# A change to a kernel

A Trainium2 kernel in raw Bass. Each change is traced through the code before it is run; then its result is given, and at the end why.

## The inputs

From the reference program:

~~~python
kernel_name = 'mk_decoder_preln_d1_seqx_r8_b2b85b'
~~~

The reference program's inputs, by name, type and shape:

~~~text
x: float32 [32, 56, 256]
ctx_2048: float32 [32, 1500, 256]
mask_BxS2_ik0: int32 [32, 1500]
L0_attn_W_kvd: float32 [256, 64]
L0_attn_b_kvd: float32 [64]
L0_attn_W_ku: float32 [64, 2048]
L0_attn_b_ku: float32 [2048]
L0_attn_W_vu: float32 [64, 2048]
L0_attn_b_vu: float32 [2048]
L0_attn_W_kr: float32 [64, 1024]
L0_attn_b_kr: float32 [1024]
L0_attn_W_qd: float32 [256, 192]
L0_attn_b_qd: float32 [192]
L0_attn_W_qu: float32 [192, 2048]
L0_attn_b_qu: float32 [2048]
L0_attn_W_qr: float32 [192, 1024]
L0_attn_b_qr: float32 [1024]
L0_attn_W_o: float32 [2048, 256]
L0_attn_b_o: float32 [256]
L0_xattn_Wq: float32 [256, 256]
L0_xattn_bq: float32 [256]
L0_xattn_Wk: float32 [256, 256]
L0_xattn_bk: float32 [256]
L0_xattn_Wv: float32 [256, 256]
L0_xattn_bv: float32 [256]
L0_xattn_Wo: float32 [256, 256]
L0_xattn_bo: float32 [256]
L0_xattn_ln_gamma: float32 [256]
L0_xattn_ln_beta: float32 [256]
L0_xattn_residual_scale: float32 []
L0_ffn_w_gating: float32 [2, 256, 1024]
L0_ffn_w_linear: float32 [1024, 256]
~~~

## The kernel

This version passes the check below. Parts that the changes do not touch are left out, as marked.

~~~python
from contextlib import ExitStack
import numpy as np
import concourse.bass as bass
from concourse import mybir
F32 = mybir.dt.float32
F32R = mybir.dt.float32r
BF16 = mybir.dt.bfloat16
FP8 = mybir.dt.float8e4
I32 = mybir.dt.int32
ACT = mybir.ActivationFunctionType
ALU = mybir.AluOpType
AX_X = mybir.AxisListType.X
P = 128
B, S, H = 32, 56, 256
KT = H // P
PAIRS = B // 2
T = 2 * S
SUP = 4
PPS = PAIRS // SUP
N = PPS * T
NH = 16
HD, RD, KVC, QC = 128, 64, 64, 192
HR = RD // 2
A_SCALE = 1.0 / float(np.sqrt(HD + RD))
QUADS = NH // 4
PPR = 2
ROUNDS = PAIRS // PPR
NR = PPR * T
UNITS = PPR * QUADS
EPS = 1e-5
CL = 1500
TK = 125
TILES = CL // TK
CHUNKS = 3
CK = CL // CHUNKS
TPC = CK // TK
XD = H // NH
HPT = P // XD
QW = HPT * S
PR = 4
MADE = 5
CLIP = 50.0
E_HI, E_LO = float(np.exp(np.float64(CLIP))), float(np.exp(np.float64(-CLIP)))
RS_MAX = 0.3
# ... lines 45 to 52 stand in the diff
    with ExitStack() as ctx:
        banks = ctx.enter_context(nc.psum_tensor("banks", [P, 8, 512], F32))
        bank = [banks[:, i, :] for i in range(8)]
        X = ctx.enter_context(nc.sbuf_tensor("X", [T, PAIRS, H], F32))
        ident = ctx.enter_context(nc.sbuf_tensor("ident", [P, P], F32))
        MV2 = ctx.enter_context(nc.sbuf_tensor("MV2", [T, PAIRS, 2], F32))
        latent_attention(nc, d, (bank, X, (MV2,), ident, banks))
        MV3 = ctx.enter_context(nc.sbuf_tensor("MV3", [T, PAIRS, 2], F32))
        WG8 = ctx.enter_context(nc.sbuf_tensor("WG8", [P, 2 * KT * F], BF16))
        WL8 = ctx.enter_context(nc.sbuf_tensor("WL8", [P, FT * H], BF16))
        mem = (bank, X, (MV2, MV3, WG8, WL8), ident, banks)
        cross_attention(nc, d, mem)
        feed_forward(nc, d, mem, out)
def tools(nc, stack, tag):
    def sb(name, shape, dt=F32):
        return stack.enter_context(nc.sbuf_tensor(f"{tag}_{name}", shape, dt))
    def sem(name):
        return stack.enter_context(nc.semaphore(f"{tag}_{name}"))
    return sb, sem
def norm_buffers(sb, sem, name):
    return dict(
        stats=sb(f"{name}_stats", [T, PAIRS, 6]), mv=sb(f"{name}_mv", [T, PAIRS, 2]),
        var=sb(f"{name}_var", [T, PAIRS]), sd=sb(f"{name}_sd", [T, PAIRS]), rstd=sb(f"{name}_rstd", [T, PAIRS]),
        stats_done=sem(f"{name}_stats_done"), aggregated=sem(f"{name}_aggregated"),
        var_ready=sem(f"{name}_var_ready"), sd_ready=sem(f"{name}_sd_ready"), rstd_ready=sem(f"{name}_rstd_ready"),
    )
def norm_vector(nc, dve, n, rows):
    for g in range(PAIRS):
        nc.vector.bn_stats(n["stats"][:, g, :], rows[:, g, :]).then_inc(n["stats_done"], 1)
    for g in range(PAIRS):
        dve.wait_ge(n["stats_done"], g + 1)
        nc.vector.bn_aggr(n["mv"][:, g, :], n["stats"][:, g, :]).then_inc(n["aggregated"], 1)
    dve.wait_ge(n["aggregated"], PAIRS)
    norm_scales(nc, dve, n)
def norm_scales(nc, dve, n):
    nc.vector.tensor_scalar(n["var"][:, :], n["mv"][:, :, 1], EPS, None, ALU.add).then_inc(n["var_ready"], 1)
    dve.wait_ge(n["sd_ready"], 1)
    nc.vector.reciprocal(n["rstd"][:, :], n["sd"][:, :]).then_inc(n["rstd_ready"], 1)
    dve.wait_ge(n["rstd_ready"], 1)
def norm_scalar(nc, act, n):
    act.wait_ge(n["var_ready"], 1)
    nc.scalar.activation(n["sd"][:, :], n["var"][:, :], ACT.Sqrt).then_inc(n["sd_ready"], 1)
def normalize(nc, n, out, rows, g):
    return nc.vector.tensor_scalar(out, rows[:, g, :], n["mv"][:, g, 0:1], n["rstd"][:, g:g + 1],
                                   ALU.subtract, ALU.mult)
def transpose_rows(nc, pe, XN, ident, bank, xn_ready, bank_read, turned):
    n = 0
    for s in range(SUP):
        pe.wait_ge(xn_ready, PPS * (s + 1))
        for kt in range(KT):
            if n >= 4:
                pe.wait_ge(bank_read, n - 3)
            for p in range(PPS):
                mm = nc.tensor.transpose(bank[n % 4][:, p * T:(p + 1) * T],
                                         XN[:, s * PPS + p, kt * P:(kt + 1) * P], ident[0:T, 0:T])
            mm.then_inc(turned, 1)
            n += 1
def transpose_copies(nc, act, XT, bank, bank_read, turned):
    for n in range(SUP * KT):
        s, kt = n // KT, n % KT
        act.wait_ge(turned, n + 1)
        nc.scalar.activation(XT[:, kt, s * N:(s + 1) * N], bank[n % 4][:, 0:N], ACT.Copy).then_inc(bank_read, 1)
def latent_attention(nc, d, mem):
    bank, X, ffm, ident, banks = mem
    with ExitStack() as stack:
        sb, sem = tools(nc, stack, "la")
# ... lines 119 to 124 left out
        WKR = [sb(f"WKR{part}", [P, NH * RD], F32R) for part in ("high", "low")]
        AqS = [[sb(f"AqS{i}{part}", [P, NH * RD], F32R) for i in range(2)] for part in ("high", "low")]
        WKS = [sb(f"WKS{part}", [P, NH * RD], F32R) for part in ("high", "low")]
# ... lines 128 to 139 left out
def fold_weights(nc, d, mem, la):
    bank, X, ffm, ident, banks = mem
    XT, WD, bD, Aq, AqS, U, BQ, CC, WKR, WKS, BKR, BQS, BKS, WVO, OB, COS, SIN, MASK = la
    ATTN_LOADS = 16
    with ExitStack() as stack:
        sb, sem = tools(nc, stack, "fw")
# ... lines 146 to 156 left out
        XN = sb("XN", [T, PAIRS, H])
# ... lines 158 to 163 left out
        zeroed, ones_ready, prod_ready, bvb_ready = sem("zeroed"), sem("ones_ready"), sem("prod_ready"), sem("bvb_ready")
        xn_ready, turned, bank_read = sem("xn_ready"), sem("turned"), sem("bank_read")
# ... lines 166 to 168 left out
        def swap_halves(copy, part):
            for half in range(2):
                cols = [slice(b * RD + (1 - half) * HR, b * RD + (2 - half) * HR) for b in range(2)]
                for i in range(2):
                    dst = AqS[part][i][:, :].rearrange("p (k b a r) -> p k b a r", b=2, a=2, r=HR)
                    for b in range(2):
                        copy(dst[:, :, b, half, :], Aq[part][i][:, b::2, cols[b]])
                dst, src = (t[part][:, :].rearrange("p (h a r) -> p h a r", a=2, r=HR) for t in (WKS, WKR))
                last = copy(dst[:, :, half, :], src[:, :, 1 - half, :])
            last.then_inc(swapped_ready, 1)
        with nc.Block() as block:
            @block.sync
            def _(sp):
                sp.dma_start(X[:, :, :], d["x"].rearrange("(g t) h -> t g h", t=T)).then_inc(x_in, 16)
                sp.dma_start(ident[:, :], d["ident"]).then_inc(ident_in, 16)
# ... lines 184 to 209 left out
            @block.gpsimd
            def _(pool):
                nc.gpsimd.memset(AW[1][:, :, :], 0.0).then_inc(zeroed, 1)
                nc.gpsimd.memset(U[1][:, :], 0.0).then_inc(zeroed, 1)
                nc.gpsimd.memset(KRW[:, :], 0.0).then_inc(zeroed, 1)
                nc.gpsimd.memset(ONES[:, :], 1.0).then_inc(ones_ready, 1)
                pool.wait_ge(qk_in, 16 * 3)
                nc.gpsimd.tensor_tensor(PROD[:, :], BQU[:, :], KUA[:, :, KVC], ALU.mult).then_inc(prod_ready, 1)
                pool.wait_ge(fold_in, 16 * 4)
                nc.gpsimd.tensor_copy(BVB[:, :, :], BVU[:, :].unsqueeze(2).to_broadcast([P, NH, T])).then_inc(bvb_ready, 1)
            @block.vector
            def _(dve):
                dve.wait_ge(x_in, 16)
                norm_vector(nc, dve, n1, X)
                for g in range(PAIRS):
                    normalize(nc, n1, XN[:, g, :], X, g).then_inc(xn_ready, 1)
                dve.wait_ge(small_done, 1)
                dve.wait_ge(attn_in, 16 * ATTN_LOADS)
                for b in range(2):
                    r, l = slice(b * RD, (b + 1) * RD), slice((1 - b) * RD, (2 - b) * RD)
                    nc.vector.tensor_copy(BQ[r, b::2], BQ2[r, :])
                    mm = nc.vector.tensor_copy(BQ[l, b::2], bank[6][l, 0:NH // 2])
                mm.then_inc(small_read, 1)
                dve.wait_ge(small_done, 2)
                nc.vector.tensor_copy(CC[:, :], bank[6][0:T, 0:NH]).then_inc(small_read, 1)
                for i in range(2):
                    dve.wait_ge(high_ready, i + 1)
                    nc.vector.tensor_tensor(Aq[1][i][:, :, :], AW[i][:, :, :], Aq[0][i][:, :, :], ALU.subtract).then_inc(low_ready, 1)
                dve.wait_ge(high_ready, 3)
                nc.vector.tensor_tensor(WKR[1][:, :], KRW[:, :], WKR[0][:, :], ALU.subtract).then_inc(low_ready, 1)
                dve.wait_ge(low_ready, 3)
                swap_halves(nc.vector.tensor_copy, 1)
                dve.wait_ge(small_done, 3)
                nc.vector.tensor_tensor(OB[:, :], bank[7][0:T, 0:H], BO[:, :], ALU.add).then_inc(small_read, 1)
            @block.scalar
            def _(act):
                norm_scalar(nc, act, n1)
                act.wait_ge(zeroed, 3)
                for j in range(QUADS):
                    for i, rows in enumerate((P, QC - P)):
                        act.wait_ge(qa_done, 2 * j + i + 1)
                        a = bank[4 + i][0:rows, 0:4 * (KVC + 1)].rearrange("p (a b n) -> p a b n", a=2, b=2)
                        for b in range(2):
                            nc.scalar.activation(by_two[i][0:rows, 2 * j:2 * j + 2, b, (1 - b) * KVC:(2 - b) * KVC], a[:, :, b, 0:KVC], ACT.Copy)
                        nc.scalar.activation(U[i][0:rows, 4 * j:4 * j + 4].rearrange("p (a b) -> p a b", b=2), a[:, :, :, KVC], ACT.Copy).then_inc(qa_read, 1)
                transpose_copies(nc, act, XT, bank, bank_read, turned)
                act.wait_ge(qa_read, 2 * QUADS)
                act.wait_ge(attn_in, 16 * ATTN_LOADS)
                for i in range(2):
                    nc.scalar.activation(Aq[0][i][:, :, :], AW[i][:, :, :], ACT.Copy).then_inc(high_ready, 1)
                nc.scalar.activation(WKR[0][:, :], KRW[:, :], ACT.Copy).then_inc(high_ready, 1)
                act.wait_ge(high_ready, 3)
                swap_halves(lambda dst, src: nc.scalar.activation(dst, src, ACT.Copy), 0)
                for i in range(NH // 4):
                    act.wait_ge(vo_done, i + 1)
                    nc.scalar.activation(WVO[:, 2 * i:2 * i + 2, :],
                                         bank[i % 4][:, 0:2 * H].rearrange("p (a n) -> p a n", a=2), ACT.Copy).then_inc(vo_read, 1)
            @block.tensor
            def _(pe):
                pe.wait_ge(qk_in, 16 * 3)
                for j in range(QUADS):
                    for i, rows in enumerate((slice(0, P), slice(P, QC))):
                        if j:
                            pe.wait_ge(qa_read, 2 * j - 1 + i)
                        for q in range(4):
                            h = 4 * j + q
                            mm = nc.tensor.matmul(bank[4 + i][0:rows.stop - rows.start, q * (KVC + 1):(q + 1) * (KVC + 1)],
                                                  QUT[:, h, rows], KUA[:, h, :], start=True, stop=True)
# ... lines 278 to 284 left out
                pe.wait_ge(prod_ready, 1)
# ... lines 286 to 293 left out
                pe.wait_ge(bank_read, SUP * KT)
# ... lines 295 to 301 left out
def latent_loop(nc, mem, la):
    bank, X, ffm, ident, banks = mem
# ... lines 304 to 307 left out
    ROUND_TILES = 4 + PER_SLOT * UNITS
# ... lines 309 to 313 left out
    with ExitStack() as stack:
        sb, sem = tools(nc, stack, "ll")
# ... lines 316 to 361 left out
        with nc.Block() as block:
            @block.tensor
            def _(pe):
# ... lines 365 to 370 left out
                def await_bank(r, tile, first):
                    old, at = (r, tile - 4) if tile >= 4 else (r - 1, tile - 4 + ROUND_TILES)
                    if first and tile < 4:
                        return
                    if at < 2:
                        pe.wait_ge(c_read, old * 4 + at + 3)
                        pe.wait_ge(c_low, old * 2 + at + 1)
                        return
                    pe.wait_ge(tile_read, old * READS + at - 1)
                    if at in query_at:
                        pe.wait_ge(abs_ready, old * NH + query_at[at] + 1)
# ... lines 382 to 399 left out
                def tile(r, k, kind, first):
                    at = place(k, kind)
                    await_bank(r, at, first)
                    dst = bank[at % 4]
# ... lines 404 to 431 left out
                def output(u, p):
                    pe.wait_ge(z_ready, u + 1)
                    for m in range(NH // 2):
                        mm = nc.tensor.matmul(bank[O_BANK][0:T, 0:H], ZZ[p][:, m, :], WVO[:, m, :],
                                              start=(m == 0), stop=(m == NH // 2 - 1))
                    mm.then_inc(o_done, 1)
# ... lines 438 to 487 left out
            def _(act):
# ... lines 489 to 494 left out
                def turned(u, k):
                    act.wait_ge(t_done, u + 1)
                    nc.scalar.activation(PT[k % 2][:, :, :], heads(bank[T_BANK][0:T, 0:4 * T]), ACT.Copy).then_inc(pt_ready, 1)
                def latent_half(r, par, k, q):
                    h = 2 * k + q
                    rows = latent_rows(h)
                    at = place(k, q)
# ... lines 502 to 536 left out
            def _(dve):
                def cosines(r, k, kind, dst, rows, bias):
                    at = place(k, kind)
# ... lines 540 to 542 left out
                def sines(r, k, kind, dst, bias):
                    at = place(k, kind)
# ... lines 545 to 655 left out
            def _(pool):
# ... lines 657 to 660 left out
                def add_sines(dst, k, src, before):
                    for q in range(2):
# ... lines 663 to 665 left out
                        rows = rope_rows(h)
# ... lines 667 to 691 left out
def cross_attention(nc, d, mem):
    bank, X, ffm, ident, banks = mem
    with ExitStack() as stack:
        sb, sem = tools(nc, stack, "xa")
# ... lines 696 to 713 left out
def cross_queries(nc, d, mem, xa, bq, CTX, CH, CW):
    bank, X, ffm, ident, banks = mem
    WK, WV, WO, bk, bv, BO, RS, GAM, BET, QT, D4, D2, SCL, BIA = xa
    with ExitStack() as stack:
        sb, sem = tools(nc, stack, "xq")
# ... lines 719 to 734 left out
        xn_ready, turned, bank_read = sem("xn_ready"), sem("turned"), sem("bank_read")
        q_done, q_high, q_read = sem("q_done"), sem("q_high"), sem("q_read")
        mask_step, rs_step, high_ready, low_ready = sem("mask_step"), sem("rs_step"), sem("high_ready"), sem("low_ready")
        with nc.Block() as block:
            @block.sync
            def _(sp):
                for tile, name in ((WQ, "Wq"), (WK0, "Wk"), (WV0, "Wv"), (WO, "Wo")):
                    sp.dma_start(tile[:, :, :], d[name].rearrange("(k p) n -> p k n", p=P)).then_inc(w_in, 16)
                for tile, name in ((bq, "bq"), (bk, "bk"), (bv, "bv"), (BO0, "bo"), (RS0, "rs"), (D4, "diag4"), (D2, "diag2"),
                                   (GAM, "gamma"), (BET, "beta")):
                    sp.dma_start(tile[:, :], d[name]).then_inc(w_in, 16)
                sp.dma_start(MI[:, :], d["mask"]).then_inc(mask_in, 16)
                sp.dma_start(WR[:, :].rearrange("p (a n) -> p a n", a=2 * KT), d["w_gating"].rearrange("g (k p) n -> p (g k) n", p=P)).then_inc(wg_in, 16)
                sp.dma_start(WL[:, :].rearrange("p (m n) -> p m n", m=FT), d["w_linear"].rearrange("(m p) n -> p m n", p=P)).then_inc(wl_in, 16)
                sp.dma_start(CTX[:, :, :], d["ctxT"][0, :, :].rearrange("(k p) n -> p k n", p=P)).then_inc(ctx_in, 16)
                sp.wait_ge(w_in, 16 * 13)
            @block.vector
            def _(dve):
                def clamp_chunk(c):
                    src, _dst, at = chunks[c]
# ... lines 755 to 758 left out
                def finish_chunk(c):
                    _src, dst, at = chunks[c]
# ... lines 761 to 770 left out
                for n in range(SUP * KT):
                    s, m = n // KT, n % KT
                    at = slice(s * N, (s + 1) * N)
# ... lines 774 to 785 left out
            def _(pool):
                pool.wait_ge(mask_in, 16)
                nc.gpsimd.tensor_copy(MF[:, :], MI[:, :]).then_inc(mask_step, 1)
                pool.wait_ge(mask_step, 1)
                nc.gpsimd.tensor_scalar(AT[:, :], MF[:, :], 0.5, None, ALU.is_gt).then_inc(mask_step, 1)
                pool.wait_ge(mask_step, 2)
                nc.gpsimd.tensor_scalar(SCL[:, :], AT[:, :], 1.0 / float(np.sqrt(XD)), None, ALU.mult).then_inc(mask_step, 1)
                nc.gpsimd.tensor_scalar(BIA[:, :], AT[:, :], CLIP, -CLIP, ALU.mult, ALU.add).then_inc(mask_step, 1)
                for i, (parts, whole) in enumerate(((WK, WK0), (WV, WV0))):
                    pool.wait_ge(high_ready, i + 1)
                    nc.gpsimd.tensor_tensor(parts[1][:, :, :], whole[:, :, :], parts[0][:, :, :], ALU.subtract).then_inc(low_ready, 1)
                for c in range(len(chunks)):
                    pool.wait_ge(wq_clamped, c + 1)
                    nc.gpsimd.tensor_tensor(CF[c][:, :], HF[c][:, :], CF[c][:, :], ALU.subtract).then_inc(wq_rest, 1)
                for i in range(MADE):
                    pool.wait_ge(ctx_high, i + 1)
                    nc.gpsimd.tensor_tensor(context_piece(CW, i), context_piece(CTX, i), context_piece(CH, i), ALU.subtract)
            @block.scalar
            def _(act):
                def half_chunk(c):
                    src, _dst, at = chunks[c]
                    act.wait_ge(wg_in if src is WR else wl_in, 16)
                    nc.scalar.activation(HF[c][:, :], src[:, at], ACT.Copy, scale=0.5, saturate=False).then_inc(wq_half, 1)
                norm_scalar(nc, act, n2)
                transpose_copies(nc, act, XT, bank, bank_read, turned)
                act.wait_ge(w_in, 16 * 13)
                for parts, whole in ((WK, WK0), (WV, WV0)):
                    nc.scalar.activation(parts[0][:, :, :], whole[:, :, :], ACT.Copy).then_inc(high_ready, 1)
                for n in range(SUP * KT):
                    s, m = n // KT, n % KT
                    act.wait_ge(q_done, n + 1)
                    nc.scalar.activation(QT[0][:, m, s * N:(s + 1) * N], bank[4 + n % 4][:, 0:N], ACT.Identity,
                                         bias=bq[:, m:m + 1]).then_inc(q_high, 1)
                    if n >= WSTART:
                        half_chunk(n - WSTART)
                for c in range(SUP * KT - WSTART, len(chunks)):
                    half_chunk(c)
                act.wait_ge(ctx_in, 16)
                for i in range(MADE):
                    nc.scalar.activation(context_piece(CH, i), context_piece(CTX, i), ACT.Copy).then_inc(ctx_high, 1)
            @block.tensor
            def _(pe):
                transpose_rows(nc, pe, XN, ident, bank, xn_ready, bank_read, turned)
                pe.wait_ge(w_in, 16 * 13)
                for n in range(SUP * KT):
                    s, m = n // KT, n % KT
                    pe.wait_ge(bank_read, KT * (s + 1))
                    if n >= 4:
                        pe.wait_ge(q_read, n - 3)
                    for kt in range(KT):
                        mm = nc.tensor.matmul(bank[4 + n % 4][:, 0:N], WQ[:, kt, m * P:(m + 1) * P], XT[:, kt, s * N:(s + 1) * N],
                                              start=(kt == 0), stop=(kt == KT - 1))
                    mm.then_inc(q_done, 1)
def cross_loop(nc, d, mem, xa, CTX, CH, CW):
    bank, X, ffm, ident, banks = mem
# ... lines 841 to 847 left out
    with ExitStack() as stack:
        sb, sem = tools(nc, stack, "xl")
# ... lines 850 to 865 left out
        _MV2, MV3, _WG8, _WL8 = ffm
# ... lines 867 to 892 left out
        with nc.Block() as block:
            @block.sync
            def _(sp):
                def pair(g, first, last):
                    for k in range(2 * CHUNKS):
                        q = CHUNKS + k
                        c = q % CHUNKS
                        if last and q >= 2 * CHUNKS:
                            continue
                        if not first or KT * (q - CHUNKS + 1) > C_AHEAD:
                            sp.wait_ge(ctx_low, g * 2 * STEPS + KT * (q - CHUNKS + 1) - C_AHEAD)
                        src = d["ctxT"][bass.ds(g * 2 + q // CHUNKS, 1), :, c * CK:(c + 1) * CK].rearrange("b (k p) n -> p (b k) n", p=P)
                        sp.dma_start(CTX[:, :, c * CK:(c + 1) * CK], src).then_inc(ctx_in[c], 16)
                pairs(sp, pair)
            @block.gpsimd
            def _(pool):
                nc.gpsimd.memset(ONES[:, :], 1.0).then_inc(ones_ready, 1)
                pool.wait_ge(ones_ready, 1)
                def add_delta(g, step):
                    if step == 0:
                        pool.wait_ge(dn_ready, g + 1)
                        nc.gpsimd.tensor_tensor(DL[:, :], DL[:, :], GAM[:, :], ALU.mult).then_inc(affine, 1)
                    elif step == 1:
                        pool.wait_ge(affine, g * 2 + 1)
                        nc.gpsimd.tensor_tensor(DL[:, :], DL[:, :], BET[:, :], ALU.add).then_inc(affine, 1)
                    else:
                        pool.wait_ge(affine, g * 2 + 2)
                        xg = X[:, bass.ds(g, 1), :]
                        nc.gpsimd.tensor_tensor(xg, xg, DL[:, :].unsqueeze(1), ALU.add).then_inc(x_added, 1)
                def spread_queries(g, j, b):
                    for part in range(2):
                        q = QT[part][:, :, bass.ds(g * T + j * S, S)]
                        nc.gpsimd.tensor_tensor(
                            QB[j][part][:, :, :, :], q.unsqueeze(2).to_broadcast([P, KT, 4, S]),
                            D4[:, :].unsqueeze(1).unsqueeze(3).to_broadcast([P, KT, 4, S]), ALU.mult).then_inc(qb_ready, 1)
                    pool.wait_ge(qb_ready, b * QB_STEPS + QB_STEPS)
                def mask_columns(g, j, b):
                    at = bass.ds(g * 2 * TILES + j * TILES, TILES)
                    nc.gpsimd.tensor_copy(SCB[j][:, :], SCL[:, at])
                    nc.gpsimd.tensor_copy(BIB[j][:, :], BIA[:, at]).then_inc(mb_ready, 1)
                    pool.wait_ge(mb_ready, b + 1)
                def pair(g, first, last):
                    for s in range(2 * STEPS):
# ... lines 936 to 938 left out
                        if more(last, s, C_AHEAD):
                            i = (s + C_AHEAD) % STEPS
                            pool.wait_ge(ctx_high, g * 2 * STEPS + s + 1)
                            nc.gpsimd.tensor_tensor(context_piece(CW, i), context_piece(CTX, i), context_piece(CH, i), ALU.subtract).then_inc(ctx_low, 1)
# ... lines 943 to 959 left out
            def _(pe):
# ... lines 961 to 967 left out
                def keys(p, i):
                    c, m = i // KT, i % KT
                    split_products(bank[K_BANK][:, 0:CK], lambda a, kt: WK[a][:, kt, m * P:(m + 1) * P],
                                   lambda a, kt: ctx_parts[a][:, kt, c * CK:(c + 1) * CK]).then_inc(k_done, 1)
                def values(n, u, tiles, early=False):
                    for i in tiles:
# ... lines 974 to 976 left out
                        split_products(bank[V_BANK[i]][0:TK, 0:H], lambda a, kt: ctx_parts[a][:, kt, t * TK:(t + 1) * TK],
                                       lambda a, kt: WV[a][:, kt, :]).then_inc(v_done, 1)
                def scores(n, j, u, early):
                    if u % 2 == 0:
                        pe.wait_ge(k_ready, n + 2)
                    for i in range(2):
# ... lines 983 to 985 left out
                        for m in range(KT):
                            for a, c in ((0, 0), (0, 1), (1, 0)):
                                for half in range(2):
                                    rows = half_rows(half)
# ... lines 990 to 995 left out
                def values_product(n, u):
                    pe.wait_ge(v_ready, n * 2 + 2)
                    for i in range(2):
                        t = 2 * u + i
                        pe.wait_ge(clipped, n * 2 + i + 1)
                        for kt in range(KT):
                            for c in range(GROUPS):
                                mm = nc.tensor.matmul(
# ... lines 1004 to 1006 left out
                                    start=(t == 0 and kt == 0), stop=(t == TILES - 1), skip_group_check=True)
                    mm.then_inc(pv_done, 1)
                def denominators(b, j):
                    pe.wait_ge(summed, b * AC + AC)
                    for kt in range(KT):
                        for c in range(GROUPS):
                            mm = nc.tensor.matmul(
                                bank[O_BANK][c * 32:(c + 1) * 32, (KT + kt) * PAIR_COLS:(KT + kt + 1) * PAIR_COLS], ONES[:, :],
                                ACC[j][:, c // 2, pair_columns(c, kt)], start=True, stop=True, skip_group_check=True)
                    mm.then_inc(den_done, 1)
                def project(g):
                    pe.wait_ge(cn_ready, g * 2 + 2)
                    for kt in range(KT):
                        mm = nc.tensor.matmul(bank[K_BANK][0:T, 0:H], CN[:, kt, :], WO[:, kt, :], start=(kt == 0), stop=(kt == KT - 1))
# ... lines 1021 to 1062 left out
                project(PAIRS - 1)
            @block.scalar
            def _(act):
# ... lines 1066 to 1075 left out
                def values_out(n, u, early=False):
                    if not early:
                        act.wait_ge(pv_done, n - 1)
                    for i in range(2):
                        act.wait_ge(v_done, n * 2 + i + 1)
                        nc.scalar.activation(V[(2 * u + i) % PR][:, :], bank[V_BANK[i]][0:TK, 0:H], ACT.Copy).then_inc(v_ready, 1)
                def pair(g, first, last):
                    for s in range(2 * STEPS):
# ... lines 1084 to 1101 left out
                        if more(last, s, C_AHEAD):
# ... lines 1103 to 1105 left out
                            nc.scalar.activation(context_piece(CH, i), context_piece(CTX, i), ACT.Copy).then_inc(ctx_high, 1)
# ... lines 1107 to 1116 left out
                delta_rstd(PAIRS - 1)
            @block.vector
            def _(dve):
# ... lines 1120 to 1123 left out
                def add_tile(b, j, n, i, t):
                    if t >= 1:
# ... lines 1126 to 1129 left out
                        nc.vector.tensor_tensor(ACC[j][:, :, :], prev[:, :, :], PB[t % PR][:, :, :], ALU.add).then_inc(summed, 1)
                def keys_low(p, i):
                    c, m = i // KT, i % KT
                    at = slice(c * CK, (c + 1) * CK)
                    dve.wait_ge(kh_ready, p + 1)
                    nc.vector.scalar_tensor_tensor(out=KX[1][:, m, at], in0=bank[K_BANK][:, 0:CK], scalar=bk[:, m:m + 1],
                                                   in1=KX[0][:, m, at], op0=ALU.add, op1=ALU.subtract).then_inc(k_ready, 1)
                def by_head(at):
                    return bank[O_BANK][:, at:at + KT * PAIR_COLS].rearrange("p (k h s) -> p k h s", k=KT, h=2)
                def read_output(b):
# ... lines 1140 to 1142 left out
                    nc.vector.tensor_scalar(OM[:, :, :], src[:, :, 0, :], D2[:, 0:1], None, ALU.mult).then_inc(o_half, 1)
                    dve.wait_ge(o_half, b + 1)
                    nc.vector.scalar_tensor_tensor(out=OR[:, :, :], in0=src[:, :, 1, :], scalar=D2[:, 1:2], in1=OM[:, :, :],
                                                   op0=ALU.mult, op1=ALU.add).then_inc(o_read, 1)
                    src = by_head(KT * PAIR_COLS)
                    nc.vector.tensor_scalar(DM[:, :, :], src[:, :, 0, :], D2[:, 0:1], None, ALU.mult).then_inc(d_half, 1)
                    dve.wait_ge(d_half, b + 1)
                    nc.vector.scalar_tensor_tensor(out=DR[:, :, :], in0=src[:, :, 1, :], scalar=D2[:, 1:2], in1=DM[:, :, :],
                                                   op0=ALU.mult, op1=ALU.add).then_inc(d_read, 1)
                def normalize_output(b, j, step):
                    if step == 0:
                        dve.wait_ge(d_read, b + 1)
                        nc.vector.scalar_tensor_tensor(out=DE[:, :, :], in0=DR[:, :, :], scalar=1e-8, in1=DR[:, :, :],
                                                       op0=ALU.mult, op1=ALU.add).then_inc(post, 1)
                    elif step == 1:
                        dve.wait_ge(post, b * POST + 1)
                        nc.vector.reciprocal(RD_[:, :, :], DE[:, :, :]).then_inc(post, 1)
                    elif step == 2:
                        dve.wait_ge(post, b * POST + 2)
                        dve.wait_ge(o_read, b + 1)
                        nc.vector.tensor_tensor(CR[:, :, :], OR[:, :, :], RD_[:, :, :], ALU.mult).then_inc(post, 1)
                    else:
                        dve.wait_ge(post, b * POST + 3)
                        nc.vector.tensor_tensor(CN[:, :, j * S:(j + 1) * S], CR[:, :, :], bv[:, :].unsqueeze(2).to_broadcast([P, KT, S]),
                                                ALU.add).then_inc(cn_ready, 1)
                def read_delta(g):
                    dve.wait_ge(delta_done, g + 1)
                    nc.vector.scalar_tensor_tensor(out=DL[:, :], in0=bank[K_BANK][0:T, 0:H], scalar=RS[:, 0:1], in1=BO[:, :],
                                                   op0=ALU.mult, op1=ALU.add).then_inc(delta_ready, 1)
# ... lines 1172 to 1174 left out
                def delta_step(g, i):
# ... lines 1176 to 1179 left out
                    elif i == 2:
                        nc.vector.tensor_scalar(DV[:, :], DMV[:, 1:2], EPS, None, ALU.add).then_inc(dn_var, 1)
                    elif i == 3:
                        nc.vector.tensor_scalar(DL[:, :], DL[:, :], DMV[:, 0:1], DR_[:, 0:1], ALU.subtract, ALU.mult).then_inc(dn_ready, 1)
                    elif i == 4:
                        nc.vector.bn_stats(NS[:, :].unsqueeze(1), X[:, bass.ds(g, 1), :]).then_inc(n3_stats, 1)
                    elif i == 5:
                        nc.vector.bn_aggr(NMV[:, :], NS[:, :]).then_inc(n3_aggregated, 1)
                    else:
                        nc.vector.tensor_copy(MV3[:, bass.ds(g, 1), :], NMV[:, :].unsqueeze(1)).then_inc(n3_kept, 1)
# ... lines 1190 to 1213 left out
                        add_tile(b, j, n, 1, 2 * u + 1)
                        if before and u == 1:
                            normalize_output(b - 1, 1 - j, 1)
                        if before and u == 2:
                            normalize_output(b - 1, 1 - j, 3)
                        if len(norm) > 1:
                            delta_step(g - 1, norm[1])
                        if more(last, s, K_AHEAD):
                            keys_low(n + K_AHEAD, (s + K_AHEAD) % STEPS)
                for p in range(K_AHEAD):
                    keys_low(p, p)
                pairs(dve, pair)
                read_output(B - 1)
                for step in range(4):
                    normalize_output(B - 1, 1, step)
                read_delta(PAIRS - 1)
                for step in range(DELTA_STEPS):
                    await_step(PAIRS - 1, step)
                    delta_step(PAIRS - 1, step)
def feed_forward(nc, d, mem, out):
    bank, X, ffm, ident, banks = mem
    with ExitStack() as stack:
        sb, sem = tools(nc, stack, "ff")
        _MV2, MV3, WG8, WL8 = ffm
        IDB = sb("IDB", [P, P], BF16)
        XB = sb("XB", [P, KT, B * S], BF16)
        XQ = sb("XQ", [T, PAIRS, H], BF16)
        X8 = sb("X8", [T, PAIRS, H], FP8)
# ... lines 1242 to 1285 stand in the diff
        PR_ = [sb(f"PR{i}", [P, N], BF16) for i in range(2)]
        H8 = [sb(f"H8{i}", [P, N], FP8) for i in range(2)]
        T8 = [sb(f"T8{i}", [P, N], FP8) for i in range(4)]
        C8 = [sb(f"C8{i}", [P, N], BF16) for i in range(2)]
        D8 = [sb(f"D8{i}", [P, N], BF16) for i in range(2)]
# ... lines 1291 to 1352 stand in the diff
                        if u >= 2:
                            act.wait_ge(rest_ready, u - 1)
# ... lines 1355 to 1404 stand in the diff
                    for p in range(PPS):
                        sp.wait_ge(r_ready, it * PPS + p + 1)
                        sp.dma_start(out[bass.ds((it * PPS + p) * T, T), :], R[p][:, :]).then_inc(stored[p], 16)
                for p in range(PPS):
                    sp.wait_ge(stored[p], 16 * SUP)
def tables():
    freq = (np.float32(1.0) / np.power(np.float32(10000.0), np.arange(0, RD, 2, dtype=np.float32) / np.float32(RD))).astype(np.float32)
    ang = np.arange(S, dtype=np.float32)[None, :] * freq[:, None]
    cos, sin = np.cos(ang).astype(np.float32), np.sin(ang).astype(np.float32)
    rows = np.arange(T)
    seen = (rows[:, None] // S == rows[None, :] // S) & (rows[None, :] <= rows[:, None])
    part = np.arange(P)
    return {
        "cos": np.concatenate([cos] * (P // HR), 0),
        "sin": np.concatenate([-sin, sin] * (P // RD), 0),
        "mask_add": np.where(seen, np.float32(0.0), np.float32(-1e30)).astype(np.float32),
        "ident": np.eye(P, dtype=np.float32),
        "diag4": ((part[:, None] % 64) // XD == np.arange(4)[None, :]).astype(np.float32),
        "diag2": ((part[:, None] % 32) // XD == np.arange(2)[None, :]).astype(np.float32),
    }
def kernel(**inputs):
    import concourse.bacc as bacc
    from concourse.bass_utils import run_bass_kernel_spmd as run
    a = {k: np.asarray(v) for k, v in inputs.items()}
    def row(v):
        return np.ascontiguousarray(np.broadcast_to(v.reshape(1, -1), (T, v.size)))
    def heads(w):
# ... lines 1432 to 1459 left out
~~~

## The check

Each version is built for the chip and then run in the instruction-level simulator with its race detector on. The run must end, and the outputs must be finite and agree with the reference within bounds. A version can fail by a data race, a semaphore race, a deadlock, NaN or inf, wrong values, a read of memory that it has not written, or a refusal by the build. The simulator fills memory that was never written with NaN and refuses most reads of bytes that still belong to an earlier tile.

## Change 1, to the kernel above

~~~diff
--- before.py
+++ after.py
@@ -45,8 +45,6 @@
 F = 1024
 FT = F // P
 FP8_MAX = 240.0
-OUT_LAG = 6
-READ_LAG = 4
 WCH = 1024
 WSTART = 3
 def build(nc, d, out):
@@ -1242,44 +1240,6 @@
         var, sd, rstd = (sb(f"n3_{n}", [T, PAIRS]) for n in ("var", "sd", "rstd"))
         var_ready, sd_ready, rstd_ready, x8_ready = sem("var_ready"), sem("sd_ready"), sem("rstd_ready"), sem("x8_ready")
         xq_ready, turned, bank_read, id_ready = sem("xq_ready"), sem("turned"), sem("bank_read"), sem("id_ready")
-        with nc.Block() as block:
-            @block.scalar
-            def _(act):
-                act.wait_ge(var_ready, 1)
-                nc.scalar.activation(sd[:, :], var[:, :], ACT.Sqrt).then_inc(sd_ready, 1)
-                nc.scalar.activation(IDB[:, :], ident[:, :], ACT.Copy).then_inc(id_ready, 1)
-                for n in range(SUP * KT):
-                    s, kt = n // KT, n % KT
-                    act.wait_ge(turned, n + 1)
-                    nc.scalar.activation(XB[:, kt, s * N:(s + 1) * N], bank[n % 4][:, 0:N // 2].bitcast(BF16), ACT.Copy).then_inc(bank_read, 1)
-            @block.vector
-            def _(dve):
-                nc.vector.tensor_scalar(var[:, :], MV3[:, :, 1], EPS, None, ALU.add).then_inc(var_ready, 1)
-                dve.wait_ge(sd_ready, 1)
-                nc.vector.reciprocal(rstd[:, :], sd[:, :]).then_inc(rstd_ready, 1)
-                dve.wait_ge(rstd_ready, 1)
-                for g in range(PAIRS):
-                    nc.vector.tensor_scalar(X8[:, g, :], X[:, g, :], MV3[:, g, 0:1], rstd[:, g:g + 1],
-                                            ALU.subtract, ALU.mult, saturate=False).then_inc(x8_ready, 1)
-                    if g % PPS == PPS - 1:
-                        at = slice(g - PPS + 1, g + 1)
-                        dve.wait_ge(x8_ready, g + 1)
-                        nc.vector.tensor_copy(XQ[:, at, :], X8[:, at, :]).then_inc(xq_ready, 1)
-            @block.tensor
-            def _(pe):
-                pe.wait_ge(id_ready, 1)
-                n = 0
-                for s in range(SUP):
-                    pe.wait_ge(xq_ready, s + 1)
-                    for kt in range(KT):
-                        if n >= 4:
-                            pe.wait_ge(bank_read, n - 3)
-                        dst = bank[n % 4][:, 0:N // 2].bitcast(BF16)
-                        for p in range(PPS):
-                            mm = nc.tensor.transpose(dst[:, p * T:(p + 1) * T], XQ[:, s * PPS + p, kt * P:(kt + 1) * P],
-                                                     IDB[0:T, 0:T])
-                        mm.then_inc(turned, 1)
-                        n += 1
         G = [sb(f"G{i}", [P, N], BF16) for i in range(2)]
         GV = [sb(f"GV{i}", [P, N], BF16) for i in range(2)]
         UP = [sb(f"UP{i}", [P, N], BF16) for i in range(2)]
@@ -1291,62 +1251,88 @@
         A8 = [sb(f"A8{i}", [P, FT, N], BF16) for i in range(2)]
         Y = [sb(f"Y{i}", [T, H], BF16) for i in range(2)]
         R = [sb(f"R{i}", [T, H]) for i in range(PPS)]
-        gu_done, gate_ready, gv_ready, prod_ready, t_ready, half_ready = (
-            sem(s) for s in ("gu_done", "gate_ready", "gv_ready", "prod_ready", "t_ready", "half_ready"))
-        up_ready = [sem(f"up_ready{i}") for i in range(2)]
+        gu_done, gate_ready, up_ready, gv_ready, prod_ready, t_ready, half_ready = (
+            sem(s) for s in ("gu_done", "gate_ready", "up_ready", "gv_ready", "prod_ready", "t_ready", "half_ready"))
         clamped, rest_ready, a_ready, y_done, y_ready, r_ready = (
             sem(s) for s in ("clamped", "rest_ready", "a_ready", "y_done", "y_ready", "r_ready"))
         stored = [sem(f"stored{p}") for p in range(PPS)]
         FF_UNITS = SUP * FT
-        def pair_after(n, lag):
-            i = n - FT - lag
+        ROWS_AT, TURN_AT, OUT_LAG = {1: 0, 2: 1, 3: 2, 4: 3}, 5, 6
+        def pair_after(n):
+            i = n - FT - OUT_LAG
             return (i // FT) * PPS + i % FT if i >= 0 and i % FT < PPS else None
-        def pairs_within(lag):
-            return sum(pair_after(n, lag) is not None for n in range(FF_UNITS))
-        def up_on_scalar(n):
-            return n % 2 == 1
+        def outputs_before(n):
+            return sum(pair_after(i) is not None for i in range(n))
+        def turned_half(kt):
+            return bank[6 + kt][:, H:H + N // 2].bitcast(BF16)
         with nc.Block() as block:
             @block.tensor
             def _(pe):
+                def turn(s, n):
+                    pe.wait_ge(xq_ready, s + 1)
+                    if s:
+                        pe.wait_ge(bank_read, KT * s)
+                        if outputs_before(n):
+                            pe.wait_ge(y_ready, outputs_before(n))
+                    for kt in range(KT):
+                        for p in range(PPS):
+                            mm = nc.tensor.transpose(turned_half(kt)[:, p * T:(p + 1) * T], XQ[:, s * PPS + p, kt * P:(kt + 1) * P],
+                                                     IDB[0:T, 0:T])
+                        mm.then_inc(turned, 1)
                 def output(g):
                     it, p = g // PPS, g % PPS
                     pe.wait_ge(a_ready, it * FT + FT)
+                    if p == 0:
+                        pe.wait_ge(bank_read, KT * min(SUP, it + 2))
                     if g >= 2:
                         pe.wait_ge(y_ready, g - 1)
                     for m in range(FT):
                         mm = nc.tensor.matmul(bank[6 + g % 2][0:T, 0:H], A8[it % 2][:, m, p * T:(p + 1) * T], WL8[:, m * H:(m + 1) * H],
                                               start=(m == 0), stop=(m == FT - 1))
                     mm.then_inc(y_done, 1)
+                pe.wait_ge(id_ready, 1)
+                turn(0, 0)
                 for n in range(FF_UNITS):
                     it, m = n // FT, n % FT
+                    if m == 0:
+                        pe.wait_ge(bank_read, KT * (it + 1))
                     if n >= 3:
                         pe.wait_ge(gate_ready, n - 2)
-                        pe.wait_ge(up_ready[(n - 3) % 2], (n - 3) // 2 + 1)
+                        pe.wait_ge(up_ready, n - 2)
                     for a in range(2):
                         for kt in range(KT):
                             w = WG8[:, ((a * KT + kt) * F + m * P):((a * KT + kt) * F + (m + 1) * P)]
                             mm = nc.tensor.matmul(bank[2 * (n % 3) + a][:, 0:N], w, XB[:, kt, it * N:(it + 1) * N],
                                                   start=(kt == 0), stop=(kt == KT - 1))
                     mm.then_inc(gu_done, 1)
-                    if pair_after(n, OUT_LAG) is not None:
-                        output(pair_after(n, OUT_LAG))
-                for g in range(pairs_within(OUT_LAG), PAIRS):
+                    if m == TURN_AT and it + 1 < SUP:
+                        turn(it + 1, n)
+                    if pair_after(n) is not None:
+                        output(pair_after(n))
+                for g in range(outputs_before(FF_UNITS), PAIRS):
                     output(g)
             @block.scalar
             def _(act):
+                def keep_turned(s):
+                    for kt in range(KT):
+                        act.wait_ge(turned, s * KT + kt + 1)
+                        nc.scalar.activation(XB[:, kt, s * N:(s + 1) * N], turned_half(kt), ACT.Copy).then_inc(bank_read, 1)
+                act.wait_ge(var_ready, 1)
+                nc.scalar.activation(sd[:, :], var[:, :], ACT.Sqrt).then_inc(sd_ready, 1)
+                nc.scalar.activation(IDB[:, :], ident[:, :], ACT.Copy).then_inc(id_ready, 1)
+                keep_turned(0)
                 for n in range(FF_UNITS + 2):
                     if n < FF_UNITS:
                         i = n % 2
                         act.wait_ge(gu_done, n + 1)
                         nc.scalar.activation(G[i][:, :], bank[2 * (n % 3)][:, 0:N], ACT.Copy).then_inc(gate_ready, 1)
-                        if up_on_scalar(n):
-                            if n >= 2:
-                                act.wait_ge(prod_ready, n - 1)
-                            nc.scalar.activation(UP[i][:, :], bank[2 * (n % 3) + 1][:, 0:N], ACT.Copy).then_inc(up_ready[i], 1)
-                        act.wait_ge(gate_ready, n + 1)
                         if n >= 2:
                             act.wait_ge(prod_ready, n - 1)
+                        nc.scalar.activation(UP[i][:, :], bank[2 * (n % 3) + 1][:, 0:N], ACT.Copy).then_inc(up_ready, 1)
+                        act.wait_ge(gate_ready, n + 1)
                         nc.scalar.activation(GV[i][:, :], G[i][:, :], ACT.Gelu_apprx_tanh).then_inc(gv_ready, 1)
+                        if n % FT == TURN_AT and n // FT + 1 < SUP:
+                            keep_turned(n // FT + 1)
                     if n >= 2:
                         u = n - 2
                         act.wait_ge(prod_ready, u + 1)
@@ -1355,50 +1341,67 @@
                         nc.scalar.activation(H8[u % 2][:, :], PR_[u % 2][:, :], ACT.Copy, scale=0.5, saturate=False).then_inc(half_ready, 1)
             @block.gpsimd
             def _(pool):
-                for u in range(FF_UNITS):
-                    i = u % 2
-                    pool.wait_ge(clamped, u + 1)
-                    if u >= 2:
-                        pool.wait_ge(a_ready, u - 1)
-                    nc.gpsimd.tensor_tensor(D8[i][:, :], H8[i][:, :], C8[i][:, :], ALU.subtract).then_inc(rest_ready, 1)
+                for g in range(PAIRS):
+                    it, p = g // PPS, g % PPS
+                    pool.wait_ge(y_ready, g + 1)
+                    if it:
+                        pool.wait_ge(stored[p], it * 16)
+                    nc.gpsimd.tensor_tensor(R[p][:, :], X[:, g, :], Y[g % 2][:, :], ALU.add).then_inc(r_ready, 1)
             @block.vector
             def _(dve):
-                def finish(u):
-                    if u >= 2 * FT:
-                        dve.wait_ge(y_done, (u // FT - 1) * PPS)
-                    dve.wait_ge(rest_ready, u + 1)
-                    nc.vector.scalar_tensor_tensor(out=A8[(u // FT) % 2][:, u % FT, :], in0=D8[u % 2][:, :], scalar=2.0, in1=T8[u % 4][:, :],
-                                                   op0=ALU.mult, op1=ALU.add).then_inc(a_ready, 1)
-                def add_output(g):
-                    it, p = g // PPS, g % PPS
+                def rows(g):
+                    nc.vector.tensor_scalar(X8[:, g, :], X[:, g, :], MV3[:, g, 0:1], rstd[:, g:g + 1],
+                                            ALU.subtract, ALU.mult, saturate=False).then_inc(x8_ready, 1)
+                def widen(s):
+                    at = slice(s * PPS, (s + 1) * PPS)
+                    dve.wait_ge(x8_ready, (s + 1) * PPS)
+                    nc.vector.tensor_copy(XQ[:, at, :], X8[:, at, :]).then_inc(xq_ready, 1)
+                def keep_output(g):
                     dve.wait_ge(y_done, g + 1)
+                    if g >= 2:
+                        dve.wait_ge(r_ready, g - 1)
                     nc.vector.tensor_copy(Y[g % 2][:, :], bank[6 + g % 2][0:T, 0:H]).then_inc(y_ready, 1)
-                    dve.wait_ge(y_ready, g + 1)
-                    if it:
-                        dve.wait_ge(stored[p], it * 16)
-                    nc.vector.tensor_tensor(R[p][:, :], X[:, g, :], Y[g % 2][:, :], ALU.add).then_inc(r_ready, 1)
-                for n in range(FF_UNITS + 4):
-                    if n < FF_UNITS:
-                        i = n % 2
-                        if not up_on_scalar(n):
-                            dve.wait_ge(gu_done, n + 1)
-                            nc.vector.tensor_copy(UP[i][:, :], bank[2 * (n % 3) + 1][:, 0:N]).then_inc(up_ready[i], 1)
-                    if 2 <= n < FF_UNITS + 2:
-                        u = n - 2
+                nc.vector.tensor_scalar(var[:, :], MV3[:, :, 1], EPS, None, ALU.add).then_inc(var_ready, 1)
+                dve.wait_ge(sd_ready, 1)
+                nc.vector.reciprocal(rstd[:, :], sd[:, :]).then_inc(rstd_ready, 1)
+                dve.wait_ge(rstd_ready, 1)
+                for g in range(PPS):
+                    rows(g)
+                widen(0)
+                for n in range(FF_UNITS + 2):
+                    u = n - 2
+                    if u >= 0:
                         dve.wait_ge(half_ready, u + 1)
                         nc.vector.tensor_scalar(C8[u % 2][:, :], H8[u % 2][:, :], FP8_MAX / 2, -FP8_MAX / 2, ALU.min, ALU.max).then_inc(clamped, 1)
                     if n < FF_UNITS:
-                        dve.wait_ge(up_ready[i], n // 2 + 1)
+                        i = n % 2
+                        dve.wait_ge(up_ready, n + 1)
                         dve.wait_ge(gv_ready, n + 1)
+                        if u >= 0:
+                            dve.wait_ge(half_ready, u + 1)
                         nc.vector.tensor_tensor(PR_[i][:, :], GV[i][:, :], UP[i][:, :], ALU.mult).then_inc(prod_ready, 1)
+                    if u >= 0:
+                        dve.wait_ge(clamped, u + 1)
+                        nc.vector.tensor_tensor(D8[u % 2][:, :], H8[u % 2][:, :], C8[u % 2][:, :], ALU.subtract).then_inc(rest_ready, 1)
+                    if n < FF_UNITS:
                         dve.wait_ge(prod_ready, n + 1)
-                        nc.vector.tensor_scalar(T8[n % 4][:, :], PR_[i][:, :], FP8_MAX, -FP8_MAX, ALU.min, ALU.max, saturate=False).then_inc(t_ready, 1)
-                    if 3 <= n < FF_UNITS + 3:
-                        finish(n - 3)
-                    if n < FF_UNITS and pair_after(n, READ_LAG) is not None and pair_after(n, READ_LAG) < pairs_within(OUT_LAG):
-                        add_output(pair_after(n, READ_LAG))
-                for g in range(pairs_within(OUT_LAG), PAIRS):
-                    add_output(g)
+                        nc.vector.tensor_scalar(T8[n % 4][:, :], PR_[n % 2][:, :], FP8_MAX, -FP8_MAX, ALU.min, ALU.max, saturate=False).then_inc(t_ready, 1)
+                    if u >= 0:
+                        if u >= 2 * FT:
+                            dve.wait_ge(y_done, (u // FT - 1) * PPS)
+                        dve.wait_ge(rest_ready, u + 1)
+                        dve.wait_ge(t_ready, u + 1)
+                        nc.vector.scalar_tensor_tensor(out=A8[(u // FT) % 2][:, u % FT, :], in0=D8[u % 2][:, :], scalar=2.0, in1=T8[u % 4][:, :],
+                                                       op0=ALU.mult, op1=ALU.add).then_inc(a_ready, 1)
+                    it, m = n // FT, n % FT
+                    if it + 1 < SUP and m in ROWS_AT:
+                        rows((it + 1) * PPS + ROWS_AT[m])
+                        if ROWS_AT[m] == PPS - 1:
+                            widen(it + 1)
+                    if n < FF_UNITS and pair_after(n) is not None:
+                        keep_output(pair_after(n))
+                for g in range(outputs_before(FF_UNITS), PAIRS):
+                    keep_output(g)
             @block.sync
             def _(sp):
                 for it in range(SUP):
~~~

### Trace

1. Hunks in order.
   - Hunk 1 drops the module constants OUT_LAG and READ_LAG.
   - Hunk 2 drops the first block of feed_forward: norm scales, X8/XQ, the transposes into banks 0 to 3, and the XB copies.
   - Hunk 3 makes up_ready one semaphore, sets ROWS_AT, TURN_AT = 5 and OUT_LAG = 6, and adds turned_half(kt) = `bank[6 + kt][:, H:H + N // 2]`. It adds turn(), new bank_read waits on PE, keep_turned() on ScalarE and all UP copies on ScalarE.
   - Hunk 4 gives the R adds to GpSimd and D8 to VectorE. It moves rows/widen into the VectorE loop, and keep_output replaces add_output.

2. Numbers: PAIRS 16, PPS 4, T 112, N 448, FT 8, KT 2, FF_UNITS 32. turned_half covers fp32 columns 256 to 479 of banks 6 and 7, which is 448 bf16. It fits the 512-column bank. Each transpose writes 112 bf16 from an even offset, so every pair fills an aligned word. output(g) writes columns 0 to 255 of bank 6 + g % 2. Bytes are disjoint, but the banks are shared.

3. Do names and first data exist? VectorE writes var, ScalarE sd, VectorE rstd, each behind its semaphore. IDB is written before id_ready. turn(0) waits xq_ready 1 from widen(0), which waits x8_ready 4. keep_turned(0) gives bank_read 2, and unit 0 waits for exactly 2. Every XB slice is written before `pe.wait_ge(bank_read, KT * (it + 1))` passes. No unwritten read here.

4. Later supers: can PE, ScalarE and VectorE block each other? rows for s = 1 run at VectorE n = 1..4, with widen(1) at n = 4. turn(1) on PE comes after unit 5, and keep_turned(1) after GV(5). VectorE n = 4 needs half_ready 3, up_ready 5 and gv_ready 5, all from ScalarE's n = 4, before GV(5). The same holds for s = 2 (n = 12, 13) and s = 3 (n = 20, 21). No cycle.

5. Where do the outputs fall? pair_after(n) uses n - 14: g = 0..3 at n = 14..17, g = 4..7 at n = 22..25, g = 8, 9 at n = 30, 31, and 10..15 in the tail. output(0) needs a_ready 8, made at VectorE n = 9. output(2) at n = 16 needs y_ready 1, made at VectorE n = 14. VectorE u = 16 (n = 18) waits y_done 4, from PE n = 17. u = 24 (n = 26) waits y_done 8, from PE n = 25. u = 31 also waits 8. The tail output(12) needs a_ready 32, and VectorE finishes u = 31 before its tail reads. It ends.

6. Ring buffers. Matmul n reuses the banks of n - 3 and waits gate_ready and up_ready n - 2, both made in order by ScalarE alone. UP[i] is rewritten after prod_ready n - 1, the product of n - 2; GV is covered by the same wait. PR_[i] waits half_ready n - 1, while its other reader T8(n - 2) stands earlier on VectorE's FIFO, with a later rest_ready wait between. H8 is guarded by `act.wait_ge(rest_ready, u - 1)`. C8 and D8 have reader and writer on VectorE with completed waits between. T8 has four slots and its read waits t_ready u + 1. These are all ordered.

7. Y and R. keep_output(g) waits r_ready g - 1, so GpSimd has read the Y slot from g - 2. GpSimd waits y_ready g + 1 and stored[p] 16·it before R[p]. Its operands X, Y and R are all in SBUF, so the ban on PSUM holds. Each semaphore has one incrementing engine, and stored[p] has one DMA in flight at a time.

8. Accumulation bits: does a transpose into bank 6 spoil an output group? A 2-byte transpose clears the bank's bits. turn() never stands inside output(), whose eight matmuls are consecutive and begin with start=True; a start clears bits, not the transposed data. Values survive.

9. Banks 6 and 7, PE transpose against VectorE's Y read. turn(3) at n = 21 has outputs_before(21) = 4 and waits y_ready 4. turn(1) and turn(2) precede any output. That direction is covered.

10. The other direction: ScalarE reads turned_half while PE writes an output. output with p == 0 waits `pe.wait_ge(bank_read, KT * min(SUP, it + 2))`. For g = 0, it = 0, the count is 4, so only turns 0 and 1 have been read. But PE's order is unit 13, turn(2), unit 14, output(0). Turn 2 is read at bank_read 5 and 6. Is another wait closing this?
   - Unit 14 waits gate_ready 12 and up_ready 12, from ScalarE unit 11. keep_turned(2) stands after GV(13).
   - output(0)'s a_ready 8 dates from unit 7.
   - The first wait for 6 is at n = 16, m == 0, after output(0) and output(1) were issued.
   - In reverse, keep_turned(2) waits turned 5 and 6, posted before output(0); no ScalarE wait before it names y_done.
   Neither access is ordered with the other: output(0) writes bank 6, partitions 0 to 111, while ScalarE may read bank 6, partitions 0 to 127. output(1) does the same on bank 7.

11. The same at the next super: turn(3) at n = 21 needs 8, output(4) at n = 22 waits KT·3 = 6, and the wait for 8 comes at n = 24. For it = 2 the count 8 is sufficient.

12. How hard is the overlap? The Trainium skill's PSUM page says TensorE and ScalarE on one bank and quadrant collide even on disjoint columns, and asks for a guard by bank. In likely timing PE runs about two units ahead, so outputs 0 and 1 may finish before ScalarE reaches keep_turned(2). The bytes stay right then. A detector that looks only at bytes or at actual overlap could stay silent; one that follows order by bank reports it.

13. VectorE against ScalarE in the same banks: keep_output(0) stands behind gv_ready 15, which ScalarE issues after keep_turned(2) on its FIFO. That is covered.

14. Weighing: deadlock, stale data and operand legality close. The one open place is output(0) and output(1), then output(4) and output(5), against keep_turned(2) and keep_turned(3), where the wait counts one turn too few. The forecast is a PSUM bank conflict between TensorE and ScalarE, with real doubt because disjoint columns and favourable timing may hide it.

Verdict before the run: it fails with a data race (chance of passing: 46 in 100).

### Result

The version failed with a data race.

~~~text
PsumBankConflict: PSUM bank conflict (core 0): Activation READ(banks) and the earlier PE WRITE(banks) both use PSUM bank 6, partitions 0-31, and nothing orders them: the earlier instruction is PE instruction #14061 and engine Activation is only synchronized with PE instructions through #14045.
Prior Instruction I-25820 :  PE Matmult out=[dt.float32@banks_set+3072:[[4096, 112], [1, 256]]] in=[dt.bfloat16@WL8_set+1792:[[2048, 128], [1, 256]], dt.bfloat16@ff_A80_set+3136:[[3584, 128], [1, 112]]] start_tensor_calc=False stop_tensor_calc=True tile_size=(128, 128) tile_position=(0, 0)  update:S[ff_y_done]++1
Current Instruction I-26215 : ACT Activation wait:S[ff_turned]>=5 out=[dt.bfloat16@ff_XB_set+896:[[3584, 128], [1, 448]]] in=[dt.bfloat16@banks_set+6656:[[8192, 128], [1, 448]], 0, 1, 0] func=ActivationFunctionType.Copy  update:S[ff_bank_read]++1
~~~

## Trying a fix

Step 10 found it: PE #14061 closes `output(0)` in bank 6, sixteen instructions beyond #14045, which posts turned 5; the Activation copies turn 2 into XB at 896. `min(SUP, it + 2)`, added by the change, must count one turn more, which also cures step 11.

~~~diff
--- before.py
+++ after.py
@@ -1284,5 +1284,5 @@
                     pe.wait_ge(a_ready, it * FT + FT)
                     if p == 0:
-                        pe.wait_ge(bank_read, KT * min(SUP, it + 2))
+                        pe.wait_ge(bank_read, KT * min(SUP, it + 3))
                     if g >= 2:
                         pe.wait_ge(y_ready, g - 1)
~~~

`output(0)` now waits for bank_read 6 and `output(4)` for 8, so both halves of the latest turn are read before banks 6 and 7 are overwritten. Turned 6 and 8 are posted earlier in PE order, and `keep_turned` needs no later output, so no cycle appears. The later `keep_output` reads follow through y_done. What remains is a second fault that the first hid, such as a missed wait in the rearranged VectorE loop; the recounted guards make that unlikely. Chance of passing: 90 in 100.

The patched version passed the check.

The patched version passed, though it was not run on a chip. The patch cures the fault: counts 6 and 8 cover the latest turn. It gives up `output(0)` and `output(4)` running beside ScalarE's reads of turns 2 and 3. No other place needs mending. The forecast's "before banks 6 and 7 are overwritten" is inexact: outputs write columns 0 to 255, and the turned halves start at 256.

## Why change 1 failed

The rule comes from the message and from the Trainium skill's PSUM page: two engines on one bank and quadrant must be ordered, whatever the address. Before the change, the transposes used banks 0 to 3 and stood in a block of their own ahead of the outputs, so ScalarE never read banks 6 and 7 here.

By the same page a chip would be harmed wherever the accesses overlap: error 1004 and wrong data read. Whether they overlap in time was not run.

The trace in hindsight. The forecast before the first run was right. Step 10 decided it, and it holds: 4 waited against 6 needed, with no ScalarE wait on `y_done`. Step 12's "PE runs about two units ahead" was a timing guess. Its doubt that a detector "could stay silent" is settled: the checker follows order by bank, despite disjoint columns. Step 11's second place, `output(4)` and `output(5)` against `keep_turned(3)`, holds on recount (6 waited, 8 needed). The message does not name it, and in the patched version the wait is 8. `output(1)` on bank 7 is likewise unnamed and covered by the same line.

To carry over. When transposes and outputs are moved into different columns of one PSUM bank, count for each output which turn PE has already issued, and require that some wait, the output's own or an earlier one, put the output after ScalarE's read of that turn, not just of the one before, or that ScalarE wait on `y_done` for the output before that read.
